# A change to a kernel

A Trainium2 kernel in raw Bass. Each change is traced through the code before it is run; then its result is given, and at the end why.

## The inputs

From the reference program:

~~~python
kernel_name = 'mk_prb_d1_jaxref_r8_cf0fcd'
_drawn_inputs = setup_inputs
def setup_inputs(seed: int=0):
    np.random.seed(seed)
    _w = jnp.asarray
    def _L0_attn_setup():
        import jax, jax.numpy as jnp
        import numpy as np
        N_HEAD = 16
        NEG_INF = jnp.finfo(jnp.float32).min
        key = jax.random.key(seed)
        k1, k2, k3, k4 = jax.random.split(key, 4)
        B, T, C = (4, 256, 128)
        x = jax.random.normal(k1, (B, T, C), dtype=jnp.float32)
        w_attn = jax.random.normal(k2, (C, 3 * C), dtype=jnp.float32) * C ** (-0.5)
        w_proj = jax.random.normal(k3, (C, C), dtype=jnp.float32) * C ** (-0.5)
        decay_raw = jax.random.normal(k4, (N_HEAD,), dtype=jnp.float32)
        return {'x': x, 'w_attn': w_attn, 'w_proj': w_proj, 'decay_raw': decay_raw}
    _L0_attn_in = _L0_attn_setup()
    def _L0_ffn_setup():
        import jax, jax.numpy as jnp
        import numpy as np
        B, T, D = (2, 256, 128)
        E, DFF, TOPK = (8, 512, 2)
        TEMPERATURE = 1.0
        key = jax.random.key(seed)
        k_x, k_w1, k_w2, k_r = jax.random.split(key, 4)
        x = jax.random.normal(k_x, (B, T, D), dtype=jnp.float32)
        W1 = jax.random.normal(k_w1, (E, DFF, D), dtype=jnp.float32) * 0.02
        W2 = jax.random.normal(k_w2, (E, D, DFF), dtype=jnp.float32) * 0.02
        Wr = jax.random.normal(k_r, (E, D), dtype=jnp.float32) * 0.02
        return {'x': x, 'W1': W1, 'W2': W2, 'Wr': Wr}
    _L0_ffn_in = _L0_ffn_setup()
    _d = {'L0_attn_x': _L0_attn_in['x'], 'L0_attn_w_attn': _L0_attn_in['w_attn'], 'L0_attn_w_proj': _L0_attn_in['w_proj'], 'L0_attn_decay_raw': _L0_attn_in['decay_raw'], 'L0_ffn_W1': _L0_ffn_in['W1'], 'L0_ffn_W2': _L0_ffn_in['W2'], 'L0_ffn_Wr': _L0_ffn_in['Wr']}
    _x0 = _d['L0_attn_x']
    _d['L0_attn_x'] = jax.random.normal(jax.random.fold_in(jax.random.key(seed), 1), (8, 512, 128), dtype=_x0.dtype)
    del _x0
    return _d
def setup_inputs(seed=0):
    import zlib
    import numpy as np
    out = dict(_drawn_inputs(seed))
    spreads = {}
    factors = {}
    for name, (base, spread) in spreads.items():
        noise = np.random.default_rng([zlib.crc32(name.encode()), seed]).standard_normal(out[name].shape)
        drawn = base * np.exp(spread * noise) if base else spread * noise
        out[name] = jnp.asarray(drawn.astype(out[name].dtype))
    for name, factor in factors.items():
        out[name] = (out[name] * factor).astype(out[name].dtype)
    return out
~~~

## The kernel

This version passes the check below. Parts that the changes do not touch are left out, as marked.

~~~python
from contextlib import ExitStack
import concourse.bass as bass
from concourse import mybir
F32 = mybir.dt.float32
F32R = mybir.dt.float32r
I32 = mybir.dt.int32
U32 = mybir.dt.uint32
BF16 = mybir.dt.bfloat16
ALU = mybir.AluOpType
ACT = mybir.ActivationFunctionType
AX = mybir.AxisListType
P = 128
BATCH, SEQ, C = 8, 512, 128
HEADS = 16
HD = C // HEADS
QUADS = 4
QROWS = P // QUADS
GROUPS = HEADS // QUADS
NGROUP = BATCH * GROUPS
TILES = SEQ // P
NTILE = BATCH * TILES
EXPERTS, DFF = 8, 512
FT = DFF // P
EPS = 1e-5
SCALE = float(HD) ** -0.5
NEG = -3.0e38
ROW_HI, ROW_LO, ROW_HI2 = 8, 16, 24
P1_UNITS = 10
P2_UNITS = 5
DVE_UNITS = (4,)
POOL_UNITS = (0, 1, 2, 3)
P1_ALL, P2_ALL = P1_UNITS * NGROUP, P2_UNITS * NGROUP
TOPK = 2
SLOTS_USED = (BATCH * SEQ * TOPK + EXPERTS * (P - 1)) // P
SLOTS = -(-SLOTS_USED // 4) * 4
ROW = C + 2
NOWHERE = 1 << 20
PICKS_STEP, GAP_STEP = 12, 13
TWO23 = 8388608.0
LOOP_FIRST, LOOP_SLOTS, LOOP_TIMES = 5, 8, 3
LAST_SLOT = NGROUP + 5
def slot_steps(n):
    steps = []
    def step(kind, index, limit, *more):
        if 0 <= index < limit:
            steps.append((kind, index - n, *more))
    def per_batch(kind, phase):
        if (n - phase) % GROUPS == 0:
            b = (n - phase) // GROUPS
            if 0 <= b < BATCH and b >= {"XT": 2, "QA": 1, "KA": 1, "V": 1}.get(kind, 0):
                steps.append((kind, b * GROUPS - n))
    step("HL", n - 1, NGROUP)
    step("P1", n, NGROUP, 0, 2)
    step("P2", n - 2, NGROUP, 0)
    step("Q", n + 1, NGROUP)
    step("PV", n - 3, NGROUP, 0)
    step("P1", n, NGROUP, 2, 4)
    step("P2", n - 2, NGROUP, 1)
    step("K", n + 1, NGROUP)
    step("PV", n - 3, NGROUP, 1)
    step("P1", n, NGROUP, 4, 6)
    step("P2", n - 2, NGROUP, 2)
    step("MT", n - 1, NGROUP)
    step("PV", n - 3, NGROUP, 2)
    per_batch("XT", -3)
    per_batch("QA", -2)
    step("P1", n, NGROUP, 6, 8)
    step("P2", n - 2, NGROUP, 3)
    step("NT", n - 4, NGROUP)
    step("PV", n - 3, NGROUP, 3)
    per_batch("KA", -2)
    step("P1", n, NGROUP, 8, 10)
    step("P2", n - 2, NGROUP, 4)
    per_batch("V", -2)
    per_batch("YT", 7)
    per_batch("PJ", 8)
    return steps
PROLOGUE = [("QA", 0), ("KA", 0), ("V", 0), ("Q", 0), ("K", 0)]
MISC_KINDS = ("QA", "KA", "V", "Q", "K", "MT", "NT", "YT", "PJ")
SECOND_PICK_SLOT = 3
START_ORDER = [*range(2, BATCH), 0, 1]
def misc_uses():
    uses = {}
    for kind, d in PROLOGUE:
        if kind in MISC_KINDS:
            uses[kind, d] = len(uses)
    for n in range(LAST_SLOT):
        for kind, d, *_ in slot_steps(n):
            if kind in MISC_KINDS:
                uses[kind, n + d] = len(uses)
    return uses
MISC = misc_uses()
MISC_PERIOD = MISC["MT", 8 + 8] - MISC["MT", 8]
class At:
    def __init__(self, i, c):
        if isinstance(i, int):
            self.i, self.c, self.looped = 0, LOOP_SLOTS * i + c, False
        else:
            self.i, self.c, self.looped = i, c, True
    def groups(self, per, more=0):
        k = per * self.c + more
        return self.i * (per * LOOP_SLOTS) + k if self.looped else k
    def batches(self, per, more=0):
        k = per * (self.c // GROUPS) + more
        return self.i * (per * LOOP_SLOTS // GROUPS) + k if self.looped else k
    def misc(self, kind, more=0):
        k = MISC[kind, self.c] + more
        return self.i * MISC_PERIOD + k if self.looped else k
    def misc_before(self, kind, groups, more=0):
        k = MISC[kind, self.c - groups] + more
        return self.i * MISC_PERIOD + k if self.looped else k
    def first(self):
        return not self.looped and self.c == 0
    @property
    def g(self):
        return self.c % GROUPS
    def ring(self, size):
        return self.c % size
    @property
    def parity(self):
        return self.c // GROUPS % 2
def run_slots(eng, steps):
    def slot(i, c, n):
        for kind, d, *more in slot_steps(n):
            if kind in steps:
                steps[kind](At(i, c + d), *more)
    for kind, d in PROLOGUE:
        if kind in steps:
            steps[kind](At(0, d))
    for n in range(LOOP_FIRST):
        slot(0, n, n)
    with eng.Fori(0, LOOP_TIMES) as i:
        for c in range(LOOP_FIRST, LOOP_FIRST + LOOP_SLOTS):
            slot(i, c, c)
    done = LOOP_FIRST + LOOP_SLOTS * LOOP_TIMES
    for n in range(done, LAST_SLOT):
        slot(0, n, n)
def build(nc, x_in, w_attn, w_proj, decay_raw, w1t, w2t, wrt, out):
    with ExitStack() as ctx:
        def sb(name, shape, dt=F32):
            return ctx.enter_context(nc.sbuf_tensor(name, shape, dt))
        def sem(name):
            return ctx.enter_context(nc.semaphore(name))
        xt_dram = nc.dram_tensor("xt_dram", (BATCH - 2, P, SEQ), F32).ap()
        rows_dram = nc.dram_tensor("rows_dram", (SLOTS * P, ROW), F32).ap()
        picked_dram = nc.dram_tensor("picked_dram", (BATCH * SEQ * TOPK, C), F32).ap()
        ps1 = ctx.enter_context(nc.psum_tensor("ps1", [P, 2, 512], F32))
        ps2 = ctx.enter_context(nc.psum_tensor("ps2", [P, 2, 2, 512], F32))
        psO = ctx.enter_context(nc.psum_tensor("psO", [P, 512], F32))
        psM = ctx.enter_context(nc.psum_tensor("psM", [P, 512], F32))
        ident = sb("ident", [P, P])
# ... lines 152 to 189 left out
        def early(*shape):
            n = 1
            for k in shape:
                n *= k
            a = start_used[0]
            start_used[0] += n
            part = probs[:].rearrange("p a u k -> p (a u k)")[:, a:a + n]
            return part.rearrange("p (a b) -> p a b", b=shape[1]) if len(shape) == 2 else part
        ones = early(P)
        before = early(P)
# ... lines 200 to 212 left out
        slot_rows = [sb(f"slot_rows{j}", [P, ROW]) for j in range(4)]
        slot_xt, slot_y4 = (values[:].rearrange("p a t h r -> p (a t h r)")[:, a:a + n * P].rearrange(
            "p (r c) -> p r c", c=P) for a, n in ((0, 2), (2 * P, 4)))
        slot_y = [slot_y4[:, j] for j in range(4)]
# ... lines 217 to 231 left out
        expert_at = sb("expert_at", [P, SLOTS], I32)
# ... lines 233 to 276 left out
        rows_loaded = [sem(f"rows_loaded{j}") for j in range(4)]
        slot_xt_full = sem("slot_xt_full")
# ... lines 279 to 285 left out
        y_sent = [sem(f"y_sent{j}") for j in range(4)]
# ... lines 287 to 295 left out
        def unit_heads(w):
            return range(QUADS) if w == 4 else range(2 * (w % 2), 2 * (w % 2) + 2)
        def apply_decay(eng, at, w):
            heads = unit_heads(w)
            unit = probs[:, at.ring(2), w, :].rearrange("p (h k) -> p h k", h=len(heads))
            weights = wdist[:, at.g * QUADS + heads[0]:at.g * QUADS + heads[-1] + 1, :]
            parts = [(0, 384), (384, 512)] if w in (2, 3) else [(0, 1024 // len(heads))]
            for a, b in parts:
                part, w_part = unit[:, :, a:b], weights[:, :, 0:b - a]
                if w in DVE_UNITS:
                    last = eng.scalar_tensor_tensor(out=part, in0=part, scalar=1.0, in1=w_part, op0=ALU.min,
                                                    op1=ALU.mult)
                else:
                    last = eng.tensor_tensor(part, part, w_part, ALU.mult)
            return last
        N_POOL_CONSTS = 4
        with nc.Block() as block:
            @block.sync
            def _(sp):
                def x_rows(b):
                    return x_in[b].rearrange("(t p) c -> p t c", p=P)
                sp.dma_start(x_all[:, 0:TILES, :], x_rows(0)).then_inc(x_loaded, 16)
                sp.dma_start(w_qkv[:], w_attn).then_inc(consts_dma, 16)
                sp.dma_start(wr[:], wrt).then_inc(consts_dma, 16)
                sp.dma_start(decay_in[:], decay_raw.rearrange("(a h) -> a h", a=1).broadcast_to([P, HEADS])
                             ).then_inc(consts_dma, 16)
                sp.dma_start(wo[:], w_proj).then_inc(consts_dma, 16)
                sp.dma_start(x_all[:, TILES:, :], x_in[1:].rearrange("b (t p) c -> p (b t) c", p=P)
                             ).then_inc(x_loaded, 16)
                sp.wait_ge(slot_table, 2)
                sp.dma_start(rows_dram.rearrange("(s p) c -> p s c", p=P),
                             empty_row[:].rearrange("p (s c) -> p s c", s=1).broadcast_to([P, SLOTS, ROW])
                             ).then_inc(filled, 16)
                for n, b in enumerate(START_ORDER[:-2]):
                    sp.wait_ge(start_xt_ready, n + 1)
                    sp.dma_start(xt_dram[b - 2], xt[:, b % 2, :]).then_inc(xt_stored[b % 2], 16)
                sp.wait_ge(zeroed, 4)
                def k_step(at):
                    sp.wait_ge(misc_free, at.misc("K", 1))
                    for quad in range(QUADS):
                        rows = slice(quad * QROWS, (quad + 1) * QROWS)
                        sp.dma_start(k_heads[at.ring(4)][rows, quad, :].bitcast(F32),
                                     k_rows[rows, at.ring(2), :].bitcast(F32)).then_inc(k_loaded, 16)
                def xt_step(at):
                    for stored in xt_stored:
                        sp.wait_ge(stored, 16 * (BATCH // 2 - 1))
                    sp.wait_ge(misc_free, at.misc_before("K", GROUPS + 1, 1))
                    sp.dma_start(xt[:, at.parity, :], xt_dram[bass.ds(at.batches(1, -2), 1)].rearrange("b p s -> p (b s)")
                                 ).then_inc(xt_loaded, 16)
                run_slots(sp, {"K": k_step, "XT": xt_step})
                sp.wait_ge(pool_probs, len(POOL_UNITS) * NGROUP)
                sp.wait_ge(dve_probs, NGROUP)
                sp.dma_start(w1, w1t).then_inc(experts_dma, 16)
                sp.dma_start(w2.rearrange("p (f c) -> p f c", c=C), w2t.rearrange("e (f p) c -> p (e f) c", p=P)
                             ).then_inc(experts_dma, 16)
                def load_rows(i, j):
                    sp.dma_start(slot_rows[j][:], rows_dram[bass.ds(i * (4 * P) + j * P, P), :]
                                 ).then_inc(rows_loaded[j], 16)
                sp.wait_ge(rows_sent, 16 * NTILE * TOPK)
                for j in range(4):
                    load_rows(0, j)
                with sp.Fori(1, SLOTS // 4) as i:
                    for j in range(4):
                        sp.wait_ge(y_sent[j], i * 16)
                        load_rows(i, j)
                for j in range(4):
                    sp.wait_ge(y_sent[j], 16 * (SLOTS // 4))
                for b in range(BATCH):
                    sp.dma_start(picked[:, b * TILES:(b + 1) * TILES].rearrange("p t k c -> p t (k c)"),
                                 picked_dram.rearrange("(b t p k) c -> b p t (k c)", b=BATCH, t=TILES, k=TOPK)[b]
                                 ).then_inc(picked_loaded[b], 16)
                for b in range(BATCH):
                    sp.wait_ge(summed, 2 * b + 2)
                    sp.dma_start(out[b].rearrange("(t p) c -> p t c", p=P),
                                 x_all[:, b * TILES:(b + 1) * TILES, :]).then_inc(out_stored, 16)
                sp.wait_ge(out_stored, 16 * BATCH)
                sp.wait_ge(xt_loaded, 16 * (BATCH - 2))
            @block.gpsimd
            def _(pool):
                nc.gpsimd.memset(ident[:], 1.0).then_inc(pool_consts, 1)
                nc.gpsimd.memset(mask_q[:], 0.0).then_inc(pool_consts, 1)
                nc.gpsimd.memset(mask_k[:], 0.0).then_inc(pool_consts, 1)
                nc.gpsimd.memset(minus_half[:], -0.5).then_inc(pool_consts, 1)
                nc.gpsimd.memset(ones[:], 1.0).then_inc(pool_consts, 1)
                nc.gpsimd.memset(empty_row[:], 0.0).then_inc(slot_table, 1)
                pool.wait_ge(slot_table, 1)
                nc.gpsimd.iota(empty_row[:, 0:1].bitcast(I32), pattern=[[0, 1]], base=NOWHERE, channel_multiplier=1
                               ).then_inc(slot_table, 1)
                pool.wait_ge(pool_consts, 5)
                nc.gpsimd.affine_select(out=ident[:], in_=ident[:], compare_op=ALU.is_equal, fill=0.0, base=0,
                                        pattern=[[-1, P]], channel_multiplier=1).then_inc(ident_ready, 1)
                nc.gpsimd.affine_select(out=mask_q[:], in_=mask_q[:], compare_op=ALU.is_ge, fill=NEG, base=0,
# ... lines 388 to 390 left out
                nc.gpsimd.iota(dist[:], pattern=[[1, SEQ]], base=0, channel_multiplier=-1,
                               allow_small_or_imprecise_dtypes=True).then_inc(ident_ready, 1)
                nc.gpsimd.iota(rank[:], pattern=[[-1, EXPERTS]], base=EXPERTS, channel_multiplier=0,
                               allow_small_or_imprecise_dtypes=True).then_inc(ident_ready, 1)
                pool.wait_ge(ident_ready, 1)
                nc.gpsimd.tensor_copy(ident_bf[:], ident[:]).then_inc(ident_ready, 1)
                nc.gpsimd.affine_select(out=before[:], in_=ones[:], compare_op=ALU.is_ge, fill=0.0, base=-1,
                                        pattern=[[1, P]], channel_multiplier=-1).then_inc(ident_ready, 1)
                nc.gpsimd.iota(slot_no[:], pattern=[[1, SLOTS]], base=0, channel_multiplier=0,
                               allow_small_or_imprecise_dtypes=True).then_inc(slot_table, 1)
                for k in range(TOPK):
                    nc.gpsimd.iota(row_ids[:, k, :], pattern=[[TOPK * P, NTILE]], base=k, channel_multiplier=TOPK
                                   ).then_inc(slot_table, 1)
                for t in k_heads:
                    nc.gpsimd.memset(t[:].bitcast(F32), 0.0).then_inc(zeroed, 1)
                pool.wait_ge(var_ready, 3)
                nc.gpsimd.tensor_tensor(rstd[:], var_eps[:], minus_half[:], ALU.pow).then_inc(rstd_ready, 1)
                for g in range(GROUPS):
                    pool.wait_ge(wdist_ready, g + 1)
                    w = wdist[:, g * QUADS:(g + 1) * QUADS, 0:P]
                    nc.gpsimd.affine_select(out=w, in_=w, compare_op=ALU.is_ge, fill=0.0, base=0,
                                            pattern=[[0, QUADS], [1, P]], channel_multiplier=-1
                                            ).then_inc(wdist_causal, 1)
                def send_rows(pick):
                    pool.wait_ge(rows_ready, pick + 1)
                    for t in range(NTILE):
                        nc.gpsimd.indirect_dma_start(
                            out=rows_dram, out_offset=bass.IndirectOffsetOnAxis(
                                ap=places[:, pick, t:t + 1].bitcast(U32), axis=0),
                            in_=xn_all[:, t, :], in_offset=None).then_inc(rows_sent, 16)
                pool.wait_ge(filled, 16)
                send_rows(0)
                send_rows(1)
                def p2_step(at, w):
                    if w not in POOL_UNITS:
                        return
                    if not at.looped and at.c < GROUPS:
                        pool.wait_ge(wdist_causal, at.c + 1)
                    pool.wait_ge(exp_ready, at.groups(P2_UNITS, w + 1))
                    apply_decay(nc.gpsimd, at, w).then_inc(pool_probs, 1)
                run_slots(pool, {"P2": p2_step})
                def slot(i, j):
                    s = i * 4 + j
                    pool.wait_ge(y_ready, s + 1)
                    nc.gpsimd.nop(nofuse=True)
                    nc.gpsimd.indirect_dma_start(
                        out=picked_dram, out_offset=bass.IndirectOffsetOnAxis(
                            ap=slot_rows[j][:, 0:1].bitcast(U32), axis=0),
                        in_=slot_y[j], in_offset=None, bounds_check=last_row, oob_is_err=False
                    ).then_inc(y_sent[j], 16)
                last_row = nc.gpsimd.to_reg(BATCH * SEQ * TOPK - 1)
                with pool.Fori(0, SLOTS // 4) as i:
                    for j in range(4):
                        slot(i, j)
            @block.scalar
            def _(act):
                act.wait_ge(dve_init, 2)
                nc.scalar.activation(dec_exp[:], dec_abs[:], ACT.Exp, scale=-1.0).then_inc(act_init, 1)
                act.wait_ge(act_init, 1)
                nc.scalar.activation(dec_log[:], dec_exp[:], ACT.Ln, bias=1.0).then_inc(act_init, 1)
                act.wait_ge(dve_init, 3)
                nc.scalar.activation(log_dist[:], dist[:], ACT.Ln, bias=1.0).then_inc(act_init, 1)
                act.wait_ge(act_init, 3)
                act.wait_ge(decay_ready, 1)
                for h in range(HEADS):
                    last = nc.scalar.activation(wdist[:, h, :], log_dist[:], ACT.Ln, bias=1.0, scale=decay[:, h:h + 1])
                last.then_inc(wdist_log, 1)
                act.wait_ge(wdist_log, 1)
                for g in range(GROUPS):
                    w = wdist[:, g * QUADS:(g + 1) * QUADS, :]
                    nc.scalar.activation(w, w, ACT.Exp, scale=-1.0).then_inc(wdist_ready, 1)
                act.wait_ge(row_masks, 1)
                for n, b in enumerate(START_ORDER):
                    act.wait_ge(start_xt_full, n + 1)
                    if n >= 2:
                        act.wait_ge(xt_stored[b % 2], 16 * (n // 2))
                    nc.scalar.activation(xt[:, b % 2, :], ps1[:, n % 2], ACT.Copy).then_inc(start_xt_ready, 1)
                act.wait_ge(logits_full, 1)
                nc.scalar.activation(logits[:], psM[:, 0:NTILE * EXPERTS], ACT.Copy).then_inc(logits_ready, 1)
                act.wait_ge(gates_step, GAP_STEP)
                nc.scalar.activation(gap_exp[:], gap_exp[:], ACT.Exp).then_inc(gap_ready, 1)
                def hi_step(kind, hi):
                    def step(at):
                        act.wait_ge(misc_full, at.misc(kind, 1))
                        nc.scalar.activation(hi[:], psM[:], ACT.Copy).then_inc(hi_ready, 1)
                    return step
                def q_step(at):
                    act.wait_ge(misc_full, at.misc("Q", 1))
                    nc.scalar.activation(q_rows[:, at.ring(4), :], psM[:], ACT.Copy).then_inc(misc_free, 1)
                def k_step(at):
                    act.wait_ge(misc_full, at.misc("K", 1))
                    nc.scalar.activation(k_rows[:, at.ring(2), :], psM[:], ACT.Identity,
                                         bias=one_row_k[:, 0:1]).then_inc(misc_free, 1)
                def v_step(at):
                    act.wait_ge(misc_full, at.misc("V", 1))
                    nc.scalar.activation(values[:, at.parity, :, :, 0:HD],
                                         psM[:].rearrange("p (t h d) -> p t h d", t=TILES, h=HEADS),
                                         ACT.Copy).then_inc(misc_free, 1)
                def p2_step(at, w):
                    act.wait_ge(p2_full, at.groups(P2_UNITS, w + 1))
                    nc.scalar.activation(probs[:, at.ring(2), w, :],
                                         ps2[:, (at.c * P2_UNITS + w) % 2].rearrange("p a b -> p (a b)"),
                                         ACT.Exp).then_inc(exp_ready, 1)
                def pv_step(at, chunk):
                    if chunk == 3:
                        act.wait_ge(pv_full, at.groups(1, 1))
                        nc.scalar.activation(o_rows[:, at.ring(2), :], psO[:], ACT.Copy).then_inc(o_ready, 1)
                def yt_step(at):
                    act.wait_ge(misc_full, at.misc("YT", 1))
                    nc.scalar.activation(yt[:], psM[:], ACT.Copy).then_inc(misc_free, 1)
                run_slots(act, {"QA": hi_step("QA", q_hi), "KA": hi_step("KA", k_hi), "Q": q_step, "K": k_step,
                                "V": v_step, "P2": p2_step, "PV": pv_step, "YT": yt_step})
                def slot(i, j):
                    s = i * 4 + j
                    act.wait_ge(up_full, s + 1)
                    nc.scalar.activation(hidden[:, j % 2], ps1[:, j % 2], ACT.Silu).then_inc(hidden_ready, 1)
                with act.Fori(0, SLOTS // 4) as i:
                    for j in range(4):
                        slot(i, j)
            @block.vector
            def _(dve):
                nc.vector.memset(values[:], 0.0).then_inc(dve_init, 1)
                dve.wait_ge(consts_dma, 16 * 4)
                nc.vector.tensor_scalar(dec_neg[:], decay_in[:], -1.0, None, ALU.mult).then_inc(row_masks_step, 1)
                dve.wait_ge(row_masks_step, 1)
                nc.vector.tensor_tensor(dec_abs[:], decay_in[:], dec_neg[:], ALU.max).then_inc(dve_init, 1)
                dve.wait_ge(ident_ready, 6)
                nc.vector.tensor_scalar(dist[:], dist[:], 0.0, None, ALU.max).then_inc(dve_init, 1)
                cols = ident[:].rearrange("p (q r) -> p q r", q=QUADS)
                nc.vector.tensor_reduce(one_row_k[:], cols[:, :, 0:2], AX.XY, ALU.add).then_inc(row_masks, 1)
                for t in (q_hi_to, q_lo_to, k_hi_to, k_lo_to):
# ... lines 522 to 526 left out
                for t, first in ((q_hi_to, ROW_HI), (q_hi_to, ROW_HI2), (q_lo_to, ROW_LO),
                                 (k_hi_to, ROW_HI), (k_hi_to, ROW_LO), (k_lo_to, ROW_HI2)):
                    nc.vector.tensor_copy(t[:].rearrange("p g (q r) -> p (g q) r", q=QUADS)[:, :, first:first + HD],
                                          ident[:].rearrange("p (h d) -> p h d", h=HEADS)).then_inc(w_rows_ready, 1)
                nc.vector.tensor_scalar(w_q[:], w_qkv[:, 0:C], SCALE, None, ALU.mult).then_inc(w_rows_ready, 1)
                dve.wait_ge(act_init, 2)
                nc.vector.scalar_tensor_tensor(out=decay[:], in0=decay_in[:], scalar=0.0, in1=dec_log[:],
# ... lines 534 to 558 left out
                def step(instruction):
                    done[0] += 1
                    instruction.then_inc(gates_step, 1)
                    dve.wait_ge(gates_step, done[0])
                lg = logits[:].rearrange("p (t e) -> p t e", e=EXPERTS)
                def wide(t):
                    return t[:].rearrange("p (t a) -> p t a", a=1).broadcast_to([P, NTILE, EXPERTS])
# ... lines 566 to 568 left out
                def first_of_best(src, top, pick):
                    step(v.tensor_reduce(top[:], src, AX.X, ALU.max))
                    step(v.tensor_tensor(pick[:], src, wide(top), ALU.is_equal))
                    step(v.tensor_tensor(pick[:], pick[:], ranks, ALU.mult))
                    step(v.tensor_reduce(best[:], pick[:], AX.X, ALU.max))
                    step(v.tensor_tensor(pick[:], pick[:], wide(best), ALU.is_equal))
# ... lines 575 to 589 left out
                def running_sums(a, b, n):
                    d = 1
                    while d < n:
                        v.tensor_copy(b[:, 0:d], a[:, 0:d])
                        step(v.tensor_tensor(b[:, d:n], a[:, d:n], a[:, 0:n - d], ALU.add))
                        a, b = b, a
                        d *= 2
                    return a, b
# ... lines 598 to 616 left out
                def set_rows(k, gate):
                    dve.wait_ge(slot_table, 5)
                    v.tensor_copy(xn_all[:, :, 0].bitcast(I32), row_ids[:, k, :])
                    v.tensor_copy(xn_all[:, :, 1], gate[:]).then_inc(rows_ready, 1)
                set_rows(0, gate1)
                def spread(t, axis, n):
                    return t.rearrange("p (a b) -> p a b", **{axis: 1}).broadcast_to([P, SLOTS, EXPERTS])
                step(v.tensor_tensor(past[:], spread(slot_no[:], "b", SLOTS), spread(ends[:], "a", EXPERTS), ALU.is_ge))
                step(v.tensor_reduce(slot_expert[:], past[:], AX.X, ALU.add))
                step(v.tensor_scalar(slot_expert[:], slot_expert[:], EXPERTS - 1.0, float(DFF), ALU.min, ALU.mult))
                v.tensor_copy(expert_at[:], slot_expert[:]).then_inc(slot_table, 1)
                def lo_step(number, hi, lo):
                    def step(at):
                        dve.wait_ge(hi_ready, at.batches(2, number))
                        nc.vector.tensor_tensor(lo[:], psM[:], hi[:].bitcast(F32), ALU.subtract).then_inc(misc_free, 1)
                    return step
                def p1_step(at, u0, u1):
# ... lines 634 to 650 left out
                def send_second():
                    dve.wait_ge(rows_sent, 16 * NTILE)
                    set_rows(1, gate2)
                def hl_step(at):
                    if not at.looped and at.c == SECOND_PICK_SLOT - 1:
                        send_second()
                    dve.wait_ge(p1_free, at.groups(P1_UNITS, P1_UNITS))
                    r = at.ring(2)
                    hi = max_cols[:, r, :, :, 0]
                    nc.vector.tensor_copy(hi.bitcast(F32R), neg_max[:, r]).then_inc(max_hi, 1)
                    dve.wait_ge(max_hi, at.groups(1, 1))
                    nc.vector.tensor_tensor(max_cols[:, r, :, :, 1], neg_max[:, r], hi,
                                            ALU.subtract).then_inc(max_ready, 1)
                def mt_step(at):
                    dve.wait_ge(misc_full, at.misc("MT", 1))
                    q = q_rows[:, at.ring(4), :]
                    nc.vector.tensor_tensor(q, psM[:], q.bitcast(F32), ALU.add).then_inc(misc_free, 1)
                def p2_step(at, w):
                    if w in DVE_UNITS:
                        if not at.looped and at.c < GROUPS:
                            dve.wait_ge(wdist_causal, at.c + 1)
                        dve.wait_ge(exp_ready, at.groups(P2_UNITS, 5))
                        apply_decay(nc.vector, at, 4).then_inc(dve_probs, 1)
                def nt_step(at):
                    dve.wait_ge(misc_full, at.misc("NT", 1))
                    o = psM[:].rearrange("p (t q r) -> p t q r", t=TILES, q=QUADS)
                    nc.vector.reciprocal(rden[:], o[:, :, :, HD]).then_inc(den_ready, 1)
                    dve.wait_ge(den_ready, at.groups(1, 1))
                    c0 = at.g * QUADS * HD
                    nc.vector.tensor_tensor(
                        y[:, at.parity, :, c0:c0 + QUADS * HD].rearrange("p t (q d) -> p t q d", q=QUADS),
                        o[:, :, :, 0:HD],
                        rden[:].rearrange("p t (q a) -> p t q a", a=1).broadcast_to([P, TILES, QUADS, HD]),
                        ALU.mult).then_inc(misc_free, 1)
                def pj_step(at):
                    dve.wait_ge(misc_full, at.misc("PJ", 1))
                    x = x_all[:, bass.ds(at.batches(TILES), TILES), :]
                    nc.vector.tensor_tensor(x, psM[:].rearrange("p (t c) -> p t c", t=TILES), x,
                                            ALU.add).then_inc(misc_free, 1)
                run_slots(dve, {"QA": lo_step(1, q_hi, q_lo), "KA": lo_step(2, k_hi, k_lo),
                                "P1": p1_step, "HL": hl_step, "MT": mt_step, "P2": p2_step, "NT": nt_step,
                                "PJ": pj_step})
                def token_copy(i, j):
                    dve.wait_ge(slot_xt_full, i * 4 + j + 1)
                    v.tensor_copy(slot_xt[:, j % 2], psM[:, 0:P]).then_inc(slot_xt_ready, 1)
                def slot(i, j, last=False):
                    s = i * 4 + j
                    dve.wait_ge(turned_full, s + 1)
                    v.tensor_copy(hidden_t[:, j % 2], ps2[:, 0, j % 2]).then_inc(turned_ready, 1)
                    if not (last and j >= 2):
                        token_copy(i, j + 2)
                    dve.wait_ge(down_full, s + 1)
                    v.tensor_scalar(slot_y[j], ps2[:, 1, j % 2, 0:C], slot_rows[j][:, 1:2], None,
                                    ALU.mult).then_inc(y_ready, 1)
                token_copy(0, 0)
                token_copy(0, 1)
                with dve.Fori(0, SLOTS // 4 - 1) as i:
                    for j in range(4):
                        slot(i, j)
                for j in range(4):
                    slot(SLOTS // 4 - 1, j, last=True)
                for b in range(BATCH):
                    x = x_all[:, b * TILES:(b + 1) * TILES, :]
                    dve.wait_ge(picked_loaded[b], 16)
                    for k in range(TOPK):
                        v.tensor_tensor(x, x, picked[:, b * TILES:(b + 1) * TILES, k, :], ALU.add).then_inc(summed, 1)
                        dve.wait_ge(summed, TOPK * b + k + 1)
            @block.tensor
            def _(pe):
                pe.wait_ge(ident_ready, 7)
                pe.wait_ge(w_rows_ready, 7)
                mm = nc.tensor.matmul
                def misc_use(at, kind):
                    if MISC[kind, at.c] or at.looped:
                        pe.wait_ge(misc_free, at.misc(kind))
                def transposes(src):
                    for t in range(TILES):
                        last = nc.tensor.transpose(psM[:, t * P:(t + 1) * P], src(t), ident[:])
                    last.then_inc(misc_full, 1)
                def start_logits(n):
                    b = START_ORDER[n]
                    pe.wait_ge(start_xt_ready, n + 1)
                    for t in range(TILES):
                        last = mm(psM[:, (b * TILES + t) * EXPERTS:(b * TILES + t + 1) * EXPERTS],
                                  xt[:, b % 2, t * P:(t + 1) * P], wr[:], start=True, stop=True)
                    return last
                for n, b in enumerate(START_ORDER):
# ... lines 738 to 744 left out
                    if n >= 1:
                        start_logits(n - 1)
                start_logits(BATCH - 1).then_inc(logits_full, 1)
                pe.wait_ge(gates_step, PICKS_STEP)
                picks = masked[:].rearrange("p t e -> p (t e)")
                mm(psO[:, 0:256], before[:], picks, start=True, stop=True)
                mm(psO[:, 256:512], ones[:], picks, start=True, stop=True).then_inc(counts_full, 1)
                def all_heads_step(kind, w):
                    def step(at):
                        misc_use(at, kind)
                        if kind == "QA" and (at.looped or at.c >= 2 * GROUPS):
                            pe.wait_ge(xt_loaded, at.batches(16, -16))
                        mm(psM[:], w, xt[:, at.parity, :], start=True, stop=True).then_inc(misc_full, 1)
                    return step
                def v_step(at):
                    misc_use(at, "V")
                    for t in range(TILES):
                        last = mm(psM[:, t * C:(t + 1) * C], xt[:, at.parity, t * P:(t + 1) * P],
                                  w_qkv[:, 2 * C:3 * C], start=True, stop=True)
                    last.then_inc(misc_full, 1)
                def rows_step(kind, hi_to, hi, lo_to, lo):
                    def step(at):
                        misc_use(at, kind)
                        mm(psM[:], hi_to[:, at.g, :], hi[:], start=True, stop=False)
                        mm(psM[:], lo_to[:, at.g, :], lo[:], start=False, stop=True).then_inc(misc_full, 1)
                    return step
                def p1_step(at, u0, u1):
                    q = q_rows[:, at.ring(4), :]
                    k = k_heads[at.ring(4)]
                    def scores(dst, tile, quad):
                        n = (tile + 1) * P
                        mm(dst[:, 0:n], q[:, tile * P:n], k[:, quad, 0:n], start=True, stop=False)
                        return mm(dst[:, n - P:n], ident_bf[:], mask_q[:], start=False, stop=True)
# ... lines 778 to 794 left out
                def mt_step(at):
                    misc_use(at, "MT")
                    pe.wait_ge(max_ready, at.groups(1, 1))
                    transposes(lambda t: max_cols[:, at.ring(2), t].rearrange("p q r -> p (q r)"))
                def p2_step(at, w):
                    q = q_rows[:, at.ring(4), :]
                    k = k_heads[at.ring(4)]
                    if w == 0:
                        pe.wait_ge(misc_free, at.misc("MT", 1))
                    if at.looped or at.c * P2_UNITS + w >= 2:
                        pe.wait_ge(exp_ready, at.groups(P2_UNITS, w - 1))
                    pair = ps2[:, (at.c * P2_UNITS + w) % 2]
                    def scores(dst, tile, quad):
                        a = tile * P
                        masked = w not in DVE_UNITS
                        last = mm(dst, k[:, quad, a:a + P], q[:, a:], start=True, stop=not masked)
                        return mm(dst[:, 0:P], ident_bf[:], mask_k[:], start=False, stop=True) if masked else last
# ... lines 812 to 836 left out
                def nt_step(at):
                    misc_use(at, "NT")
                    pe.wait_ge(o_ready, at.groups(1, 1))
                    transposes(lambda t: o_rows[:, at.ring(2), t * P:(t + 1) * P])
                def yt_step(at):
                    misc_use(at, "YT")
                    transposes(lambda t: y[:, at.parity, t, :])
                def pj_step(at):
                    misc_use(at, "PJ")
                    for t in range(TILES):
                        last = mm(psM[:, t * C:(t + 1) * C], yt[:, t * P:(t + 1) * P], wo[:], start=True, stop=True)
                    last.then_inc(misc_full, 1)
                run_slots(pe, {"QA": all_heads_step("QA", w_q[:]), "KA": all_heads_step("KA", w_qkv[:, C:2 * C]),
                               "V": v_step, "Q": rows_step("Q", q_hi_to, q_hi, q_lo_to, q_lo),
                               "K": rows_step("K", k_hi_to, k_hi, k_lo_to, k_lo), "P1": p1_step, "MT": mt_step, "P2": p2_step,
                               "PV": pv_step, "NT": nt_step, "YT": yt_step, "PJ": pj_step})
                pe.wait_ge(experts_dma, 32)
                pe.wait_ge(slot_table, 6)
                pe.wait_ge(misc_free, len(MISC))
                pe.wait_ge(exp_ready, P2_ALL)
                pe.wait_ge(p1_free, P1_ALL)
                def positive(s, less):
                    return not isinstance(s, int) or s - less >= 0
                def expert_start(i, j):
                    return nc.tensor.value_load(expert_at[0:1, bass.ds(i * 4 + j, 1)], min_val=0,
                                                max_val=(EXPERTS - 1) * DFF)
                def turn_tokens(i, j):
                    s = i * 4 + j
                    pe.wait_ge(rows_loaded[j % 4], (i + j // 4) * 16 + 16)
                    if positive(s, 1):
                        pe.wait_ge(slot_xt_ready, s)
                    nc.tensor.transpose(psM[:, 0:P], slot_rows[j % 4][:, 2:], ident[:]).then_inc(slot_xt_full, 1)
                def up(i, j):
                    s = i * 4 + j
                    at = expert_start(i, j)
                    pe.wait_ge(slot_xt_ready, s + 1)
                    if positive(s, 2):
                        pe.wait_ge(hidden_ready, s - 1)
                    mm(ps1[:, j % 2], slot_xt[:, j % 2], w1[:, bass.ds(at, DFF)], start=True, stop=True
                       ).then_inc(up_full, 1)
                def turn_hidden(i, j):
                    s = i * 4 + j
                    pe.wait_ge(hidden_ready, s + 1)
                    if positive(s, 2):
                        pe.wait_ge(turned_ready, s - 1)
                    for f in range(FT):
                        last = nc.tensor.transpose(ps2[:, 0, j % 2, f * P:(f + 1) * P],
                                                   hidden[:, j % 2, f * P:(f + 1) * P], ident[:])
                    last.then_inc(turned_full, 1)
                def down(i, j, at):
                    s = i * 4 + j
                    pe.wait_ge(turned_ready, s + 1)
                    if positive(s, 2):
                        pe.wait_ge(y_ready, s - 1)
                    for f in range(FT):
                        last = mm(ps2[:, 1, j % 2, 0:C], hidden_t[:, j % 2, f * P:(f + 1) * P],
                                  w2[:, bass.ds(at + f * C, C)], start=(f == 0), stop=(f == FT - 1))
                    last.then_inc(down_full, 1)
                def four_slots(i, last):
                    for j in range(4):
                        turn_hidden(i, j)
                        if not (last and j == 3):
                            up(i, j + 1)
                        if not (last and j >= 2):
                            turn_tokens(i, j + 2)
                        at = expert_start(i, j)
                        down(i, j, at)
                turn_tokens(0, 0)
                turn_tokens(0, 1)
                up(0, 0)
                four_slots(0, False)
                with pe.Fori(1, SLOTS // 4 - 1) as i:
                    four_slots(i, False)
                four_slots(SLOTS // 4 - 1, True)
def kernel(L0_attn_x, L0_attn_w_attn, L0_attn_w_proj, L0_attn_decay_raw, L0_ffn_W1, L0_ffn_W2, L0_ffn_Wr):
    import numpy as np
    import concourse.bacc as bacc
    from concourse.bass_utils import run_bass_kernel_spmd
    nc = bacc.Bacc("TRN2", target_bir_lowering=False, num_devices=1)
    arrays = {
        "x": np.asarray(L0_attn_x),
        "w_attn": np.asarray(L0_attn_w_attn),
        "w_proj": np.asarray(L0_attn_w_proj),
        "decay_raw": np.asarray(L0_attn_decay_raw),
        "w1t": np.asarray(L0_ffn_W1).transpose(2, 0, 1).reshape(C, EXPERTS * DFF),
        "w2t": np.asarray(L0_ffn_W2).transpose(0, 2, 1),
        "wrt": np.asarray(L0_ffn_Wr).T,
    }
    arrays = {k: np.ascontiguousarray(v) for k, v in arrays.items()}
    args = [nc.dram_tensor(k, v.shape, mybir.dt.from_np(v.dtype), kind="ExternalInput").ap() for k, v in arrays.items()]
    out = nc.dram_tensor("out", (BATCH, SEQ, C), F32, kind="ExternalOutput").ap()
    build(nc, *args, out)
    return run_bass_kernel_spmd(nc, [arrays], core_ids=[0]).results[0]["out"]
~~~

## The check

Each version is built for the chip and then run in the instruction-level simulator with its race detector on. The run must end, and the outputs must be finite and agree with the reference within bounds. A version can fail by a data race, a semaphore race, a deadlock, NaN or inf, wrong values, a read of memory that it has not written, or a refusal by the build. The simulator fills memory that was never written with NaN and refuses most reads of bytes that still belong to an earlier tile. The race detector takes semaphore waits and drains, with what follows from them, as order. Queue order serves between TensorE's matmuls and transposes, except in the row-tile case below; on another engine it does not order a compute instruction's write after an earlier compute instruction's read, whatever the distance. It also counts as data races, when nothing orders them, two engines on one PSUM bank and 32-partition quadrant, reads included; two matmuls from different row tiles of one tiling mode into one bank and quadrant; and two Pool instructions in which different Q7 cores both read or both write the same 16 partitions, the cores being counted from each operand's start partition. A wait on an engine's compute instruction covers its earlier compute instructions. Most reads of SBUF or PSUM bytes last written under another tensor's name are refused, padding included.

## Change 1, to the kernel above

~~~diff
--- before.py
+++ after.py
@@ -32,13 +32,16 @@
 P1_ALL, P2_ALL = P1_UNITS * NGROUP, P2_UNITS * NGROUP
 TOPK = 2
 SLOTS_USED = (BATCH * SEQ * TOPK + EXPERTS * (P - 1)) // P
-SLOTS = -(-SLOTS_USED // 4) * 4
+SLOTS_UNROLL = 8
+SLOT_LOOPS = -(-SLOTS_USED // SLOTS_UNROLL)
+SLOTS = SLOT_LOOPS * SLOTS_UNROLL
+RING = 4
 ROW = C + 2
 NOWHERE = 1 << 20
 PICKS_STEP, GAP_STEP = 12, 13
 TWO23 = 8388608.0
 LOOP_FIRST, LOOP_SLOTS, LOOP_TIMES = 5, 8, 3
-LAST_SLOT = NGROUP + 5
+LAST_SLOT = NGROUP + 6
 def slot_steps(n):
     steps = []
     def step(kind, index, limit, *more):
@@ -47,7 +50,7 @@
     def per_batch(kind, phase):
         if (n - phase) % GROUPS == 0:
             b = (n - phase) // GROUPS
-            if 0 <= b < BATCH and b >= {"XT": 2, "QA": 1, "KA": 1, "V": 1}.get(kind, 0):
+            if 0 <= b < BATCH and b >= {"XT": 2, "QA": 1, "KA": 1}.get(kind, 0):
                 steps.append((kind, b * GROUPS - n))
     step("HL", n - 1, NGROUP)
     step("P1", n, NGROUP, 0, 2)
@@ -56,26 +59,26 @@
     step("PV", n - 3, NGROUP, 0)
     step("P1", n, NGROUP, 2, 4)
     step("P2", n - 2, NGROUP, 1)
-    step("K", n + 1, NGROUP)
+    per_batch("QA", -2)
+    per_batch("KA", -1)
+    per_batch("YT", 8)
+    per_batch("PJ", 9)
     step("PV", n - 3, NGROUP, 1)
     step("P1", n, NGROUP, 4, 6)
     step("P2", n - 2, NGROUP, 2)
-    step("MT", n - 1, NGROUP)
+    step("K", n + 1, NGROUP)
     step("PV", n - 3, NGROUP, 2)
     per_batch("XT", -3)
-    per_batch("QA", -2)
     step("P1", n, NGROUP, 6, 8)
     step("P2", n - 2, NGROUP, 3)
+    step("MT", n - 1, NGROUP)
+    step("PV", n - 3, NGROUP, 3)
+    step("P1", n, NGROUP, 8, 10)
     step("NT", n - 4, NGROUP)
-    step("PV", n - 3, NGROUP, 3)
-    per_batch("KA", -2)
-    step("P1", n, NGROUP, 8, 10)
     step("P2", n - 2, NGROUP, 4)
-    per_batch("V", -2)
-    per_batch("YT", 7)
-    per_batch("PJ", 8)
+    per_batch("V", 1)
     return steps
-PROLOGUE = [("QA", 0), ("KA", 0), ("V", 0), ("Q", 0), ("K", 0)]
+PROLOGUE = [("QA", 0), ("KA", 0), ("Q", 0), ("K", 0)]
 MISC_KINDS = ("QA", "KA", "V", "Q", "K", "MT", "NT", "YT", "PJ")
 SECOND_PICK_SLOT = 3
 START_ORDER = [*range(2, BATCH), 0, 1]
@@ -349,17 +352,17 @@
                 sp.dma_start(w2.rearrange("p (f c) -> p f c", c=C), w2t.rearrange("e (f p) c -> p (e f) c", p=P)
                              ).then_inc(experts_dma, 16)
                 def load_rows(i, j):
-                    sp.dma_start(slot_rows[j][:], rows_dram[bass.ds(i * (4 * P) + j * P, P), :]
+                    sp.dma_start(slot_rows[j][:], rows_dram[bass.ds(i * (RING * P) + j * P, P), :]
                                  ).then_inc(rows_loaded[j], 16)
                 sp.wait_ge(rows_sent, 16 * NTILE * TOPK)
                 for j in range(4):
                     load_rows(0, j)
-                with sp.Fori(1, SLOTS // 4) as i:
-                    for j in range(4):
+                with sp.Fori(1, SLOTS // RING) as i:
+                    for j in range(RING):
                         sp.wait_ge(y_sent[j], i * 16)
                         load_rows(i, j)
                 for j in range(4):
-                    sp.wait_ge(y_sent[j], 16 * (SLOTS // 4))
+                    sp.wait_ge(y_sent[j], 16 * (SLOTS // RING))
                 for b in range(BATCH):
                     sp.dma_start(picked[:, b * TILES:(b + 1) * TILES].rearrange("p t k c -> p t (k c)"),
                                  picked_dram.rearrange("(b t p k) c -> b p t (k c)", b=BATCH, t=TILES, k=TOPK)[b]
@@ -430,17 +433,17 @@
                     apply_decay(nc.gpsimd, at, w).then_inc(pool_probs, 1)
                 run_slots(pool, {"P2": p2_step})
                 def slot(i, j):
-                    s = i * 4 + j
+                    s = i * SLOTS_UNROLL + j
                     pool.wait_ge(y_ready, s + 1)
                     nc.gpsimd.nop(nofuse=True)
                     nc.gpsimd.indirect_dma_start(
                         out=picked_dram, out_offset=bass.IndirectOffsetOnAxis(
-                            ap=slot_rows[j][:, 0:1].bitcast(U32), axis=0),
-                        in_=slot_y[j], in_offset=None, bounds_check=last_row, oob_is_err=False
-                    ).then_inc(y_sent[j], 16)
+                            ap=slot_rows[j % RING][:, 0:1].bitcast(U32), axis=0),
+                        in_=slot_y[j % RING], in_offset=None, bounds_check=last_row, oob_is_err=False
+                    ).then_inc(y_sent[j % RING], 16)
                 last_row = nc.gpsimd.to_reg(BATCH * SEQ * TOPK - 1)
-                with pool.Fori(0, SLOTS // 4) as i:
-                    for j in range(4):
+                with pool.Fori(0, SLOT_LOOPS) as i:
+                    for j in range(SLOTS_UNROLL):
                         slot(i, j)
             @block.scalar
             def _(act):
@@ -501,11 +504,11 @@
                 run_slots(act, {"QA": hi_step("QA", q_hi), "KA": hi_step("KA", k_hi), "Q": q_step, "K": k_step,
                                 "V": v_step, "P2": p2_step, "PV": pv_step, "YT": yt_step})
                 def slot(i, j):
-                    s = i * 4 + j
+                    s = i * SLOTS_UNROLL + j
                     act.wait_ge(up_full, s + 1)
                     nc.scalar.activation(hidden[:, j % 2], ps1[:, j % 2], ACT.Silu).then_inc(hidden_ready, 1)
-                with act.Fori(0, SLOTS // 4) as i:
-                    for j in range(4):
+                with act.Fori(0, SLOT_LOOPS) as i:
+                    for j in range(SLOTS_UNROLL):
                         slot(i, j)
             @block.vector
             def _(dve):
@@ -691,24 +694,24 @@
                                 "P1": p1_step, "HL": hl_step, "MT": mt_step, "P2": p2_step, "NT": nt_step,
                                 "PJ": pj_step})
                 def token_copy(i, j):
-                    dve.wait_ge(slot_xt_full, i * 4 + j + 1)
+                    dve.wait_ge(slot_xt_full, i * SLOTS_UNROLL + j + 1)
                     v.tensor_copy(slot_xt[:, j % 2], psM[:, 0:P]).then_inc(slot_xt_ready, 1)
                 def slot(i, j, last=False):
-                    s = i * 4 + j
+                    s = i * SLOTS_UNROLL + j
                     dve.wait_ge(turned_full, s + 1)
                     v.tensor_copy(hidden_t[:, j % 2], ps2[:, 0, j % 2]).then_inc(turned_ready, 1)
-                    if not (last and j >= 2):
+                    if not (last and j >= SLOTS_UNROLL - 2):
                         token_copy(i, j + 2)
                     dve.wait_ge(down_full, s + 1)
-                    v.tensor_scalar(slot_y[j], ps2[:, 1, j % 2, 0:C], slot_rows[j][:, 1:2], None,
+                    v.tensor_scalar(slot_y[j % RING], ps2[:, 1, j % 2, 0:C], slot_rows[j % RING][:, 1:2], None,
                                     ALU.mult).then_inc(y_ready, 1)
                 token_copy(0, 0)
                 token_copy(0, 1)
-                with dve.Fori(0, SLOTS // 4 - 1) as i:
-                    for j in range(4):
+                with dve.Fori(0, SLOT_LOOPS - 1) as i:
+                    for j in range(SLOTS_UNROLL):
                         slot(i, j)
-                for j in range(4):
-                    slot(SLOTS // 4 - 1, j, last=True)
+                for j in range(SLOTS_UNROLL):
+                    slot(SLOT_LOOPS - 1, j, last=True)
                 for b in range(BATCH):
                     x = x_all[:, b * TILES:(b + 1) * TILES, :]
                     dve.wait_ge(picked_loaded[b], 16)
@@ -858,24 +861,23 @@
                 def positive(s, less):
                     return not isinstance(s, int) or s - less >= 0
                 def expert_start(i, j):
-                    return nc.tensor.value_load(expert_at[0:1, bass.ds(i * 4 + j, 1)], min_val=0,
+                    return nc.tensor.value_load(expert_at[0:1, bass.ds(i * SLOTS_UNROLL + j, 1)], min_val=0,
                                                 max_val=(EXPERTS - 1) * DFF)
                 def turn_tokens(i, j):
-                    s = i * 4 + j
-                    pe.wait_ge(rows_loaded[j % 4], (i + j // 4) * 16 + 16)
+                    s = i * SLOTS_UNROLL + j
+                    pe.wait_ge(rows_loaded[j % RING], i * (SLOTS_UNROLL // RING * 16) + (j // RING + 1) * 16)
                     if positive(s, 1):
                         pe.wait_ge(slot_xt_ready, s)
-                    nc.tensor.transpose(psM[:, 0:P], slot_rows[j % 4][:, 2:], ident[:]).then_inc(slot_xt_full, 1)
-                def up(i, j):
-                    s = i * 4 + j
-                    at = expert_start(i, j)
+                    nc.tensor.transpose(psM[:, 0:P], slot_rows[j % RING][:, 2:], ident[:]).then_inc(slot_xt_full, 1)
+                def up(i, j, at):
+                    s = i * SLOTS_UNROLL + j
                     pe.wait_ge(slot_xt_ready, s + 1)
                     if positive(s, 2):
                         pe.wait_ge(hidden_ready, s - 1)
                     mm(ps1[:, j % 2], slot_xt[:, j % 2], w1[:, bass.ds(at, DFF)], start=True, stop=True
                        ).then_inc(up_full, 1)
                 def turn_hidden(i, j):
-                    s = i * 4 + j
+                    s = i * SLOTS_UNROLL + j
                     pe.wait_ge(hidden_ready, s + 1)
                     if positive(s, 2):
                         pe.wait_ge(turned_ready, s - 1)
@@ -884,7 +886,7 @@
                                                    hidden[:, j % 2, f * P:(f + 1) * P], ident[:])
                     last.then_inc(turned_full, 1)
                 def down(i, j, at):
-                    s = i * 4 + j
+                    s = i * SLOTS_UNROLL + j
                     pe.wait_ge(turned_ready, s + 1)
                     if positive(s, 2):
                         pe.wait_ge(y_ready, s - 1)
@@ -892,22 +894,26 @@
                         last = mm(ps2[:, 1, j % 2, 0:C], hidden_t[:, j % 2, f * P:(f + 1) * P],
                                   w2[:, bass.ds(at + f * C, C)], start=(f == 0), stop=(f == FT - 1))
                     last.then_inc(down_full, 1)
-                def four_slots(i, last):
-                    for j in range(4):
+                def slots(i, last):
+                    at = expert_start(i, 0)
+                    for j in range(SLOTS_UNROLL):
+                        more = not (last and j == SLOTS_UNROLL - 1)
+                        if more:
+                            at_next = expert_start(i, j + 1)
                         turn_hidden(i, j)
-                        if not (last and j == 3):
-                            up(i, j + 1)
-                        if not (last and j >= 2):
+                        if more:
+                            up(i, j + 1, at_next)
+                        if not (last and j >= SLOTS_UNROLL - 2):
                             turn_tokens(i, j + 2)
-                        at = expert_start(i, j)
                         down(i, j, at)
+                        at = at_next
                 turn_tokens(0, 0)
                 turn_tokens(0, 1)
-                up(0, 0)
-                four_slots(0, False)
-                with pe.Fori(1, SLOTS // 4 - 1) as i:
-                    four_slots(i, False)
-                four_slots(SLOTS // 4 - 1, True)
+                up(0, 0, expert_start(0, 0))
+                slots(0, False)
+                with pe.Fori(1, SLOT_LOOPS - 1) as i:
+                    slots(i, False)
+                slots(SLOT_LOOPS - 1, True)
 def kernel(L0_attn_x, L0_attn_w_attn, L0_attn_w_proj, L0_attn_decay_raw, L0_ffn_W1, L0_ffn_W2, L0_ffn_Wr):
     import numpy as np
     import concourse.bacc as bacc
~~~

### Trace

1. The diff, hunk by hunk:
 - Constants: `SLOTS_UNROLL = 8`, `SLOT_LOOPS`, `RING = 4`; `LAST_SLOT = NGROUP + 6`. `LOOP_FIRST, LOOP_SLOTS, LOOP_TIMES = 5, 8, 3` is context.
 - `per_batch`: the lower bound of 1 on V goes.
 - `slot_steps`: QA, KA (phase -1), YT (8) and PJ (9) go before PV 1; K, MT and NT go later; V gets phase 1. This touches psM, `misc_full`/`misc_free`, `xt`, `values`, `yt`, `q_hi`, `k_hi`, and every number in `MISC`.
 - `PROLOGUE` loses V.
 - sync: `4` becomes `RING`, same values.
 - gpsimd, scalar, vector: expert loops of 8 slots, rings indexed `j % RING`.
 - tensor: wait formula of `rows_loaded`, `up` gets `at`, expert registers are loaded one slot ahead.

2. Expert sizes. `SLOTS_USED` = (8192 + 8·127)//128 = 71, so `SLOT_LOOPS` = 9 and `SLOTS` = 72, as before. No buffer grows. For `rows_loaded`, slot s = 8i + j uses ring j%4; its load number is s//4 + 1 = 2i + j//4 + 1, and the new wait is 32i + 16(j//4 + 1). At j = 9 (turn_tokens from j = 7): 32i + 48, load 2i + 3. Equal. The `y_sent` waits stay `i * 16` per load trip, and 18 per ring at the end. Closed.

3. Expert registers: is `at_next` ever unset or stale? In the last call at j = 7 `more` is false, and `at = at_next` only rebinds a Python name. At j = 7 of other calls `expert_start(i, 8)` reads column 8i+8, at most 64+7 < 72. Closed.

4. V late: is `values` ready for PV? V(b) sits at slot 4b+1; PV(4b) starts at slot 4b+3. Before it on PE, P2(4b+1) unit 0 waits `pe.wait_ge(misc_free, at.misc("MT", 1))` for MT(4b+1), at slot 4b+2, after V(b) in misc order. The act copy is covered even without the unseen part of `pv_step`. The old batch's last PV(4b-5) is at slot 4b-2, before V(b) on PE, and act's write follows `misc_full` of V. Closed.

5. V late: does XT overwrite `xt` under V's read? XT(b+2) waits `misc_before("K", GROUPS + 1, 1)`, which is K(4b+3), issued at slot 4b+2, after V(b) at 4b+1. Closed by that wait, as far as the numbers are true.

6. QA/KA: QA(b) at slot 4b-2 comes after Q(4b-1) in the same slot, and Q(4b) at 4b-1 follows it. KA(b) at 4b-1 comes before K(4b) in that slot and after K(4b-1) of slot 4b-2. The `hi_ready` order QA, KA per batch is kept. YT(b) at slot 4b+8 follows NT(4b+3) at 4b+7; PJ(b) at 4b+9 follows YT(b). Data order is sound.

7. Does the loop body stand for every trip? `run_slots` emits `slot(i, c, c)` for c = 5..12 once, from `slot_steps(c)`, so the list for slot 5 serves slots 5, 13 and 21. Each per-batch kind:
 - V: slots 5 (b=1) and 9 (b=2). Both present.
 - XT: 5 (b=2), 9. QA: 6, 10. KA: 7, 11. Present.
 - YT: 8 (b=0), 12 (b=1). Present.
 - PJ, phase 9: slot 9 gives b=0. Slot 5 gives (5-9)/4 = -1, and `0 <= b` drops it.
 So the body has one PJ where eight slots need two. Slots 13 and 21, which should run PJ(1) and PJ(3), replay slot 5's list without it. Under the old phase 8, slots 8 and 12 gave b = 0 and 1, both present.

8. What do the counts say? `misc_uses` walks all slots unrolled, so it does number PJ(1) at slot 13. By hand:
 - prologue: QA 0, KA 1, Q0 2, K0 3;
 - slot 0: 4–5; slot 1: Q2 6, K2 7, MT0 8, V0 9; slot 2: 10–13; slot 3: Q4 14, KA1 15, K4 16, MT2 17; slot 4: Q5 18, K5 19, MT3 20, NT0 21;
 - slot 5: Q6 22, K6 23, MT4 24, NT1 25, V1 26;
 - slot 6: 27–31; slot 7: 32–36; slot 8: 37–41;
 - slot 9: Q10 42, PJ0 43, K10 44, MT8 45, NT5 46, V2 47;
 - slot 10: 48–52; slot 11: 53–57; slot 12: Q13 58, YT1 59, 60–62;
 - slot 13: Q14 63, PJ1 64, K14 65, MT12 66, NT9 67, V3 68; slots 14–16: 69–83; slot 17: Q18 84, PJ2 85, K18 86, MT16 87.
 `MISC_PERIOD` = 87 - 45 = 42. The emitted body, slots 5 to 12, has 62 - 22 + 1 = 41 uses.

9. First trip, i = 0: every looped number is `MISC[...]` itself, and it matches the emitted uses 22..62. All 63 uses free psM, leaving `misc_free` at 63.

10. Second trip, i = 1, on PE. P2 for c = 3, unit 0, waits for 42 + 20 + 1 = 63: met. Next comes Q with c = 6: `misc_use` runs `pe.wait_ge(misc_free, at.misc(kind))` = 42 + 22 = 64. Can anything bring a 64th? Each increment follows one misc use on psM: act's Q, K, V, YT copies and DVE's QA, KA, MT, NT, PJ steps, each after its own `misc_full` (or `hi_ready`). All 63 emitted uses are spent, and the next would be this very Q matmul, behind the wait. Act's `q_step` waits `misc_full` for 42 + 22 + 1 = 65, with 63 given. PE stays blocked for ever.

11. Could the omitted lines save it? Parts of `p1_step`, `p2_step` and `pv_step` are left out; they are not misc kinds, and `MISC` reserves one number per psM use only. The first trip's exact numbers would break if they added a `misc_free` increment there. A PE or DVE stall inside them would be the same kind of failure.

12. Does anything fail before slot 13? Ring reuse under the moves: K(n+1) refills `k_heads` of group n-3, whose P2 is at slot n-1, behind SP's `misc_free` wait on K. NT(n-5) reads `o_rows` at slot n-1, before PV(n-3) refills that half after `pv_full`. Q(n+1) refills `q_rows` of group n-3 after P2(n-3). All closed by PE order plus the `misc_full` or `pv_full` waits. psM has one user at a time through `misc_free`, so no bank conflict arises.

13. Weighing: the missing PJ(1) and PJ(3) would by themselves give wrong values, but the run does not get that far. The period of 42 against 41 emitted uses stops PE at Q of slot 13, waiting for 64 with 63 available, on every schedule. The forecast is a deadlock.

Verdict before the run: it deadlocks (chance of passing: 2 in 100).

### Result

The version deadlocked.

~~~text
DeadlockException: Deadlock detected!
simulate(): machine quiescent with 13 timeline(s) still parked — deadlock:
  Core 0: PE waits for ACT, ACT waits for PE.
  The program has branches, so an instruction said to be still to come may never run.
  Core 0: PE is stuck at I-3169 (Matmult, kernel.py:771): misc_free (Sem114) is 63 and must be >= 64. ACT I-953 (Activation, kernel.py:482) adds 1 on each pass of its loop, and ACT is stuck in that loop at I-953; 61 more instructions would add to it.
  Core 0: ACT is stuck at I-953 (Activation, kernel.py:482): misc_full (Sem113) is 63 and must be >= 65. PE I-3170 (Matmult, kernel.py:772) adds 1 on each pass of its loop, and PE is stuck in that loop at I-3169; 61 more instructions would add to it.
  Core 0: SP is stuck at I-113 (DMACopy, kernel.py:340): misc_free (Sem114) is 63
~~~

## Trying a fix

Steps 7 to 10 found it: `per_batch("PJ", 9)` leaves PJ(1) out of the emitted body, so `misc_free` stops at 63, PE needs 64, and ACT needs `misc_full` at 65. Phase 8 puts PJ at slots 8 and 12, inside the unchanged loop.

~~~diff
--- before.py
+++ after.py
@@ -63,5 +63,5 @@
     per_batch("KA", -1)
     per_batch("YT", 8)
-    per_batch("PJ", 9)
+    per_batch("PJ", 8)
     step("PV", n - 3, NGROUP, 1)
     step("P1", n, NGROUP, 4, 6)
~~~

Slots 5 to 12 now hold 42 misc uses, matching `MISC_PERIOD`, and all three trips need the same kinds; XT stays within batch 7. PJ directly follows YT, and its `misc_free` wait covers ACT's copy into `yt`. Slot 37 becomes empty, which is harmless. Starting the loop at 6 for three trips would instead emit XT(8). The remaining risk is a race from the moved PV, NT or V steps, partly hidden in left-out lines. Chance of passing: 88 in 100.

The patched version passed the check.

The run confirms that phase 8 ends the deadlock and that nothing hidden behind it fails this check; the patched version was not run on a chip. The patch cures the fault: the emitted uses equal the period. It gives up the slot between YT and PJ, so the wait in front of PJ's matmuls is for ACT's `yt` copy. Starting the loop at 6 for two trips would keep phase 9; that was not run.

## Why change 1 failed

The rule is that `run_slots` emits the loop body once, from the first trip's slot numbers, while `misc_uses` numbers every slot unrolled. A step that a range test drops from a slot in the first trip is dropped from that slot's place in all of them, yet the period counts it where later trips need it. Before the change, PJ had phase 8, whose two slots in the body both gave a valid batch. A chip would hang as well, since the same waits stand in its instruction streams (not run).

The trace in hindsight. The forecast was right. Steps 7 to 10 decided it, and recounted they hold. The "every number in `MISC`" of step 1 goes too far, since QA and KA of batch 0 keep 0 and 1, and Q of group 3 keeps 10. Step 11 concerns left-out lines, and its remark on a stall inside them is a guess. The result settles its main doubt: they add no `misc_free` increment by that point. The wrong values that step 13 expects from the missing PJ(1) and PJ(3) were not run; the patched version has both projections, in slots 12 and 20.

To carry over. When a step's phase moves in a schedule whose loop body is emitted once for its first trip, check that every trip needs the same steps as the first, so that a range test neither drops a step that a later trip needs nor keeps one that a later trip must not run, and compare the uses the body emits with the period added per trip.
